# A change to a kernel

A Trainium2 kernel in Tile for eight cores. Each change is traced through the code before it is run; then its result is given, and at the end why.

## The inputs

From the reference program:

~~~python
kernel_name = 'mk_xattn_seq_d2_seqx_r4_da6764'
~~~

The reference program's inputs, by name, type and shape, before any split over the cores:

~~~text
x: bfloat16 [8, 512, 256]
ctx_768: bfloat16 [8, 64, 192]
L0_xattn_ln1_w: bfloat16 [256]
L0_xattn_ln1_b: bfloat16 [256]
L0_xattn_ln2_w: bfloat16 [192]
L0_xattn_ln2_b: bfloat16 [192]
L0_xattn_ln3_w: bfloat16 [256]
L0_xattn_ln3_b: bfloat16 [256]
L0_xattn_Wq: bfloat16 [256, 256]
L0_xattn_Wkv: bfloat16 [192, 512]
L0_xattn_Wproj: bfloat16 [256, 256]
L0_xattn_bproj: bfloat16 [256]
L0_xattn_W1: bfloat16 [256, 1024]
L0_xattn_b1: bfloat16 [1024]
L0_xattn_W2: bfloat16 [1024, 256]
L0_xattn_b2: bfloat16 [256]
L1_xattn_Wq1: bfloat16 [256, 1024]
L1_xattn_Wk1: bfloat16 [256, 1024]
L1_xattn_Wv1: bfloat16 [256, 1024]
L1_xattn_Wo1: bfloat16 [1024, 256]
L1_xattn_bo1: bfloat16 [256]
L1_xattn_Wq2: bfloat16 [256, 1024]
L1_xattn_Wk2: bfloat16 [192, 1024]
L1_xattn_Wv2: bfloat16 [192, 1024]
L1_xattn_Wo2: bfloat16 [1024, 256]
L1_xattn_bo2: bfloat16 [256]
L1_xattn_Wp: bfloat16 [256, 2048]
L1_xattn_bp: bfloat16 [2048]
L1_xattn_Wf: bfloat16 [1024, 256]
L1_xattn_bf: bfloat16 [256]
L1_xattn_g1: bfloat16 [256]
L1_xattn_b1: bfloat16 [256]
L1_xattn_g2: bfloat16 [256]
L1_xattn_b2: bfloat16 [256]
L1_xattn_g3: bfloat16 [256]
L1_xattn_b3: bfloat16 [256]
~~~

## The kernel

This version passes the check below. Parts that the changes do not touch are left out, as marked.

~~~python
from types import SimpleNamespace
from concourse import mybir
from concourse.libnrt import (
    PhysicalAddress,
    get_dma_mask_from_physical,
    logical_to_physical_core_id,
)
from concourse.masks import make_identity
BF = mybir.dt.bfloat16
F32 = mybir.dt.float32
AF = mybir.ActivationFunctionType
ALU = mybir.AluOpType
AX = mybir.AxisListType
CORES = ("core_a", "core_b", "hbm")
# ... lines 15 to 21 stand in the diff
    return {"x": (CORES, None, None), "ctx_768": (CORES, None, None)}
def run(gen):
    for _ in gen:
        pass
def steps(gen, n):
    for _ in range(n):
        if next(gen, "end") == "end":
            return False
    return True
def seq(*gens):
    for g in gens:
        yield from g
def call(f, *a):
    f(*a)
    yield
def weave(a, b, ratio=1.0):
    acc = 0.0
    for _ in a:
        acc += ratio
        n, acc = int(acc), acc - int(acc)
        steps(b, n)
        yield
    yield from b
def kernel(tc, ins, outs):
    nc = tc.nc
    out = outs[0]
    pe, act, dve, pool, sp = nc.tensor, nc.scalar, nc.vector, nc.gpsimd, nc.sync
    with (
        tc.sbuf_pool(name="const", bufs=1) as cp,
        tc.sbuf_pool(name="w", bufs=1) as wp,
        tc.sbuf_pool(name="work", bufs=1) as sb,
        tc.sbuf_pool(name="small", bufs=4) as sm,
        tc.psum_pool(name="psum", bufs=1) as pp,
        tc.manual_schedule(engines={mybir.EngineType.Pool, mybir.EngineType.SP}),
    ):
        def ps(kind, which, shape, dt=F32):
            tag = kind + str(which)
            return pp.tile(shape, dt, name=tag, tag=tag)
        mhalf = cp.tile([128, 4], F32, name="mhalf")
        dve.memset(mhalf[:], -0.5)
        warm = cp.tile([128, 1], F32, name="warm")
        act.activation(warm[:], mhalf[:, 0:1], AF.Exp)
        ident = cp.tile([128, 128], BF, name="ident")
        make_identity(nc, ident[:])
        mask = cp.tile([128, 8], BF, name="mask")
        dve.memset(mask[:], 1.0)
        pool.affine_select(out=mask[:], in_=mask[:], pattern=[[-16, 8]], compare_op=ALU.is_ge, fill=0.0, base=0, channel_multiplier=1)
        pool.affine_select(out=mask[:], in_=mask[:], pattern=[[16, 8]], compare_op=ALU.is_ge, fill=0.0, base=15, channel_multiplier=-1)
        ones = cp.tile([128, 1], BF, name="ones")
        dve.memset(ones[:], 1.0)
        x_in = sb.tile([128, NC, D], BF, name="x_in")
        xv = ins["x"][0, :, :].rearrange("(c p) d -> p c d", p=128)
        ctx = sb.tile([64, 192], BF, name="ctx")
        v2rows = cp.tile([4, 96], BF, name="v2rows")
        vec_groups = (
            (("L0_xattn_ln1_w", 2), ("L0_xattn_ln1_b", 2)),
            (("L0_xattn_ln3_w", 2), ("L0_xattn_ln3_b", 2), ("L0_xattn_b1", 8), ("L1_xattn_g1", 2), ("L1_xattn_b1", 2)),
            (("L1_xattn_g2", 2), ("L1_xattn_b2", 2), ("L1_xattn_g3", 2), ("L1_xattn_b3", 2), ("L1_xattn_bp", 16)),
        )
        vrows, vtile, vcol = [], [], {}
        for gi, group in enumerate(vec_groups):
# ... lines 83 to 89 left out
        def load_vec(name):
            gi, r, k = vcol[name]
            sp.dma_start(out=vrows[gi][r:r + k, :], in_=ins[name][:].rearrange("(r p) -> r p", p=128))
# ... lines 93 to 95 left out
        def load_w(name, p):
# ... lines 97 to 99 left out
            sp.dma_start(out=t[:], in_=src[:, :].rearrange("(k p) m -> p k m", p=p))
            return t
        bias_bc = {}
        def load_bc(name):
            t = cp.tile([128, D], BF, name="bb_" + name)
            sp.dma_start(out=t[:], in_=ins[name][None, :].to_broadcast([128, D]))
            bias_bc[name] = t
        sp.dma_start(out=x_in[:, 0:2], in_=xv[:, 0:2])
        sp.dma_start(out=ctx[:], in_=ins["ctx_768"][0, :, :])
        load_vecs(0)
        sp.dma_start(out=x_in[:, 2:4], in_=xv[:, 2:4])
        sp.dma_start(out=v2rows[0:2, :], in_=ins["L0_xattn_ln2_w"][:].rearrange("(r p) -> r p", p=96))
        sp.dma_start(out=v2rows[2:4, :], in_=ins["L0_xattn_ln2_b"][:].rearrange("(r p) -> r p", p=96))
        Wkv = load_w("L0_xattn_Wkv", 96)
        Wq = load_w("L0_xattn_Wq", 128)
        Wproj = load_w("L0_xattn_Wproj", 128)
        load_bc("L0_xattn_bproj")
        W1 = load_w("L0_xattn_W1", 128)
        load_vecs(1)
        load_bc("L0_xattn_b2")
        W2 = load_w("L0_xattn_W2", 128)
        Wk2 = load_w("L1_xattn_Wk2", 96)
        Wq2 = load_w("L1_xattn_Wq2", 128)
        load_bc("L1_xattn_bo1")
        Wk1 = load_w("L1_xattn_Wk1", 128)
        Wq1 = load_w("L1_xattn_Wq1", 128)
        Wv1 = load_w("L1_xattn_Wv1", 128)
        load_vecs(2)
        Wv2 = load_w("L1_xattn_Wv2", 96)
        Wo1 = load_w("L1_xattn_Wo1", 128)
        load_bc("L1_xattn_bo2")
        Wo2 = load_w("L1_xattn_Wo2", 128)
        load_bc("L1_xattn_bf")
        Wp = load_w("L1_xattn_Wp", 128)
        Wf = load_w("L1_xattn_Wf", 128)
        vbd0 = cp.tile([128, 8, 34], BF, name="vbd0")
        dve.memset(vbd0[:], 0.0)
        dve.memset(vbd0[0:64, :, 16:17], 1.0)
        dve.memset(vbd0[64:128, :, 33:34], 1.0)
        vbd2 = cp.tile([128, 8, 130], BF, name="vbd2")
        dve.memset(vbd2[:], 0.0)
        dve.memset(vbd2[0:64, :, 64:65], 1.0)
        dve.memset(vbd2[64:128, :, 129:130], 1.0)
        kbd2 = sb.tile([128, 8, 128], BF, name="kbd2")
        dve.memset(kbd2[:], 0.0)
        def build_vecs(gi, which):
            n = vrows[gi].shape[0]
            t = ps("m", which, [128, n], BF)
            pe.transpose(t[:], vrows[gi][:], ident[0:n, 0:n])
            dve.tensor_copy(vtile[gi][:], t[:])
        def col(name, i):
            gi, r, _ = vcol[name]
            return vtile[gi][:, r + i:r + i + 1]
        def rows_norm(dst, src, n, npart):
            st = sm.tile([npart, n, 6], F32, name="st", tag="st%d" % npart)
            mv = sm.tile([npart, n, 2], F32, name="mv", tag="mv%d" % npart)
            rs = sm.tile([npart, n], F32, name="rs", tag="rs%d" % npart)
            for c in range(n):
                dve.bn_stats(st[:, c], src(c))
                dve.bn_aggr(mv[:, c], st[:, c])
            dve.tensor_scalar(out=rs[:], in0=mv[:, :, 1], scalar1=EPS, scalar2=None, op0=ALU.add)
# ... lines 161 to 188 stand in the diff
                yield
        def token_tile(name, tag, bufs):
            return sb.tile([128, NC, D], F32, name=name, tag=tag, bufs=bufs)
        def feat_tile(name, n, tag, bufs):
            return sb.tile([128, n, T], BF, name=name, tag=tag, bufs=bufs)
        yT = sb.tile([96, 2, 2, 64], BF, name="yT")
        cT = sb.tile([96, 2, 2, 64], BF, name="cT")
        kbd0 = sb.tile([128, 2, 8, 64], BF, name="kbd0")
        vecs2 = cp.tile([96, 4], F32, name="vecs2")
        def ctx_branch():
            v2ps = ps("o", 1, [96, 4], BF)
            pe.transpose(v2ps[:], v2rows[:], ident[0:4, 0:4])
            dve.tensor_copy(vecs2[:], v2ps[:])
            yn = sb.tile([64, 192], BF, name="yn")
            rows_norm(lambda c: yn[:], lambda c: ctx[:], 1, 64)
            cps = ps("m", 1, [96, 2, 2, 64], BF)
            for k in range(2):
                pe.transpose(cps[:, 0, k], yn[:, k * 96:(k + 1) * 96], ident[0:64, 0:64])
                pe.transpose(cps[:, 1, k], ctx[:, k * 96:(k + 1) * 96], ident[0:64, 0:64])
            yield
            for k in range(2):
                act.activation(yT[:, k], cps[:, 0, k][:, None, :].to_broadcast([96, 2, 64]), AF.Identity, bias=vecs2[:, 2 + k:3 + k], scale=vecs2[:, k:k + 1])
            for r in range(2):
                act.copy(cT[:, :, r], cps[:, 1])
            yield
            kps = ps("s", 1, [128, 2, 64])
            for m in range(2):
                for k in range(2):
                    pe.matmul(kps[:, m], lhsT=Wkv[:, k, m * 128:(m + 1) * 128], rhs=yT[:, k, 0], start=k == 0, stop=k == 1)
            for m in range(2):
                dve.tensor_tensor(
                    out=kbd0[:, m],
                    in0=kps[:, m][:, None, :].to_broadcast([128, 8, 64]),
                    in1=mask[:][:, :, None].to_broadcast([128, 8, 64]),
                    op=ALU.mult,
                )
            yield
            vp0 = ps("o", 1, [128, 8, 2, 16])
            for k in range(2):
                pe.matmul(vp0[:].rearrange("p a b c -> p (a b c)"), lhsT=yT[:, k].rearrange("p a b -> p (a b)"), rhs=Wkv[:, k, 256:512], start=k == 0, stop=k == 1)
            act.copy(vbd0[0:64, :, 0:16], vp0[0:64, :, 0])
            act.copy(vbd0[64:128, :, 17:33], vp0[64:128, :, 1])
            yield
        Mx = cp.tile([128, 2, 8, 128], BF, name="Mx")
        WqT = sb.tile([128, 8, D], BF, name="WqT", tag="P", bufs=3)
        def fold_keys(w):
            kp2 = ps("s", w, [128, 8, 64])
            for m in range(8):
                for k in range(2):
                    pe.matmul(kp2[:, m], lhsT=Wk2[:, k, m * 128:(m + 1) * 128], rhs=cT[:, k, 0], start=k == 0, stop=k == 1)
            act.copy(kbd2[0:64, :, 0:64], kp2[0:64])
            dve.tensor_copy(kbd2[64:128, :, 64:128], kp2[64:128])
        def fold_wq(w, m):
            wt = ps("s", w, [128, 4, D], BF)
            for u in range(4):
                for k in range(2):
                    pe.transpose(wt[:, u, k * 128:(k + 1) * 128], Wq2[:, k, (m + u) * 128:(m + u + 1) * 128], ident[:])
            act.copy(WqT[:, m:m + 2], wt[:, 0:2])
            dve.tensor_copy(WqT[:, m + 2:m + 4], wt[:, 2:4])
        def fold_mx(w, m):
            mp = ps("s", w, [128, 2, 4, 128])
            for k in range(2):
                for u in range(4):
                    pe.matmul(mp[:, k, u], lhsT=WqT[:, m + u, k * 128:(k + 1) * 128], rhs=kbd2[:, m + u], start=True, stop=True)
            act.copy(Mx[:, 0, m:m + 4], mp[:, 0])
            dve.tensor_copy(Mx[:, 1, m:m + 4], mp[:, 1])
        def fold_v(w):
            vp2 = ps("s", w, [128, 2, 4, 2, 64])
            for h in range(2):
                for k in range(2):
                    pe.matmul(vp2[:, h].rearrange("p a b c -> p (a b c)"), lhsT=cT[:, k].rearrange("p a b -> p (a b)"), rhs=Wv2[:, k, h * 512:(h + 1) * 512], start=k == 0, stop=k == 1)
                act.copy(vbd2[0:64, 4 * h:4 * h + 4, 0:64], vp2[0:64, h, :, 0])
                dve.tensor_copy(vbd2[64:128, 4 * h:4 * h + 4, 65:129], vp2[64:128, h, :, 1])
        rden = cp.tile([128, 3, 64], F32, name="rden")
        flag = cp.tile([1, 1], mybir.dt.int32, name="flag")
        mybad = cp.tile([128, 2], BF, name="mybad")
        allbad = cp.tile([128, 8, 2], BF, name="allbad")
        def check_range():
            cl = sm.tile([128, 3, 64], F32, name="cl", tag="cl", bufs=1)
            bad = sm.tile([128, 1], F32, name="bad", tag="bad", bufs=1)
            dve.tensor_scalar(out=cl[:], in0=rden[:], scalar1=1e-20, scalar2=1e20, op0=ALU.max, op1=ALU.min)
            dve.tensor_tensor(out=cl[:], in0=cl[:], in1=rden[:], op=ALU.not_equal)
            dve.tensor_reduce(out=bad[:], in_=cl[:], op=ALU.max, axis=AX.XY)
            dve.tensor_copy(mybad[:], bad[:].to_broadcast([128, 2]))
        def count_bad():
            fp = ps("m", 0, [1, 16])
            pe.matmul(fp[:], lhsT=ones[:], rhs=allbad[:].rearrange("p r f -> p (r f)"), start=True, stop=True)
            n = sm.tile([1, 1], F32, name="nbad", tag="nbad", bufs=1)
            dve.tensor_reduce(out=n[:], in_=fp[:], op=ALU.add, axis=AX.X)
            dve.tensor_copy(flag[:], n[:])
        def shifted_exp(terms, g, scale, dst):
            s = ps("s", 0, [128, 512])
            w = 512 // len(terms)
            for i, pairs in enumerate(terms):
                for k, (l, r) in enumerate(pairs):
                    pe.matmul(s[:, i * w:(i + 1) * w], lhsT=l, rhs=r, start=k == 0, stop=k == len(pairs) - 1)
            sv = s[:].rearrange("p (g k) -> p g k", g=g)
            mx = sm.tile([128, g], F32, name="mx", tag="mx", bufs=1)
            dve.tensor_reduce(out=mx[:], in_=sv, op=ALU.max, axis=AX.X)
            sd = sm.tile([128, 512], F32, name="sd", tag="sd", bufs=1)
            dve.tensor_tensor(out=sd[:].rearrange("p (g k) -> p g k", g=g), in0=sv, in1=mx[:][:, :, None].to_broadcast([128, g, 512 // g]), op=ALU.subtract)
            pb = sm.tile([128, 512], BF, name="pb", tag="pb", bufs=1)
            act.activation(pb[:], sd[:], AF.Exp, scale=scale)
            tp = ps("s", 1, [128, 4, 128], BF)
            for b in range(4):
                pe.transpose(tp[:, b], pb[:, b * 128:(b + 1) * 128], ident[:])
            if len(dst.shape) == 4:
                dve.tensor_copy(dst, tp[:].rearrange("p (a b) q -> p a b q", b=2))
# ... lines 297 to 307 stand in the diff
            P0 = feat_tile("P0", 8, "Px", 1)
            oT0 = feat_tile("oT0", 2, "oT0", 2)
            xTa = feat_tile("xTa", 2, "xT", 3)
# ... lines 311 to 342 stand in the diff
                    dve.reciprocal(r, o[:, :, 16])
                    on = sm.tile([128, 16, 16], BF, name="on0", tag="on0")
                    dve.tensor_tensor(out=on[:], in0=o[:, :, 0:16], in1=r[:, :, None].to_broadcast([128, 16, 16]), op=ALU.mult)
# ... lines 346 to 353 stand in the diff
            xTb = feat_tile("xTb", 2, "xT", 3)
            hT = feat_tile("hT", 8, "hT", 1)
# ... lines 356 to 368 stand in the diff
            res2 = token_tile("res2", "res", 2)
            xTc = feat_tile("xTc", 2, "xT", 3)
            qT = feat_tile("qT", 8, "qT", 2)
            kT = feat_tile("kT", 8, "qT", 2)
            oT = feat_tile("oT", 8, "oT", 2)
            v1 = sb.tile([128, NC, 16, 65], BF, name="v1", tag="v1")
# ... lines 375 to 388 stand in the diff
                    pe.matmul(v[:].rearrange("p a b -> p (a b)"), lhsT=xTc[:, k, c * 128:(c + 1) * 128], rhs=Wv1[:, k, g * 512:(g + 1) * 512], start=k == 0, stop=k == 1)
                if eng is act:
                    act.copy(v1[:, c, 8 * g:8 * g + 8, 0:64], v[:])
# ... lines 392 to 427 stand in the diff
                    P = scores(m, h)
                    yield
                    for e in extra.get(m, ()):
                        e()
                        yield
                    if prev is not None:
                        pv(m - 1, h, prev)
                        yield
                    prev = P
                pv(7, h, prev)
                yield
            x4 = token_tile("x4", "xo", 2)
            res3 = token_tile("res3", "res", 2)
            xTd = feat_tile("xTd", 2, "xT", 3)
            P2 = feat_tile("P2", 8, "Px", 1)
            oT2 = feat_tile("oT2", 8, "oT", 2)
            def ln_g2(h):
# ... lines 445 to 489 stand in the diff
                yield from out_proj(x4, oT2, Wo2, 8, res3, h)
            res4 = token_tile("res4", "res", 2)
            xTe = feat_tile("xTe", 2, "xT", 3)
            hT2 = feat_tile("hT2", 8, "hT", 1)
# ... lines 494 to 517 stand in the diff
        ov = out[:, :, :].rearrange("r (c p) d -> p c r d", p=128)
        every = sb.tile([128, NC, 8, D], BF, name="every")
        def again():
# ... lines 521 to 543 stand in the diff
                    cc.remote_dma_broadcast_einops(every[:, c], yo[:, c], remote_sem=cc.sems[c], repeat="R p f -> S p R f")
                for c in range(NC):
                    cc.wait_inc(cc.sems[c], 16, acquire=[every[:, c]])
            for c in range(NC):
                sp.dma_start(out=ov[:, c], in_=every[:, c])
        f = stages(False)
# ... lines 550 to 557 stand in the diff
        steps(B, 1)
        steps(ctxg, 1)
        steps(A, 1)
        run(ctxg)
        steps(A, 2)
        steps(B, 2)
        build_vecs(1, 1)
        steps(A, 2)
        steps(B, 2)
        steps(A, 2)
        fold_keys(0)
        steps(A, 1)
        steps(B, 2)
        fold_wq(0, 0)
        steps(A, 1)
        steps(A, 1)
        steps(B, 2)
        steps(A, 1)
        steps(B, 1)
        steps(A, 2)
        fold_wq(1, 4)
        steps(B, 1)
        steps(A, 1)
        steps(B, 2)
        steps(A, 1)
# ... lines 583 to 590 stand in the diff
            for g in range(2):
                f.proj_v(c, g, "mo"[g], 0, (act, dve)[g])
        steps(B, 1)
        fold_mx(0, 0)
        fold_mx(1, 4)
        fold_v(0)
# ... lines 597 to 617 stand in the diff
                me = arm.pa.phys
                dst = logical_to_physical_core_id(arm.logical - rank, arm.node_id_4, trn_type="TRN2")
                pa = PhysicalAddress.from_phys(dst)
                mask = get_dma_mask_from_physical(me, dst)
                cc.remote_dma(every[:, c, rank], yo[:, c], remote_sem=cc.sems[c], pid=pa.pnc, routing_id=arm.pa.rid, dma_engine_mask=mask)
# ... lines 623 to 647 stand in the diff
~~~

## The check

Each version is built for the chip and then run in the instruction-level simulator with its race detector on. The run must end, and the outputs must be finite and agree with the reference within bounds. A version can fail by a data race, a semaphore race, a deadlock, NaN or inf, wrong values, a read of memory that it has not written, or a refusal by the build. The simulator fills memory that was never written with NaN and refuses most reads of bytes that still belong to an earlier tile. Tile gives a tile its slot at its first write; tiles of one tag take their slots in the order in which the code first writes them, while other ready work may be reordered; a deadlock over slots is found when the kernel is built.

## Change 1, to the kernel above

~~~diff
--- before.py
+++ after.py
@@ -15,7 +15,6 @@
 GROUP = [list(range(8))]
 EPS = 1e-5
 T = 512
-H = 256
 NC = 4
 D = 256
 def input_shard_spec():
@@ -161,28 +160,30 @@
             pool.tensor_tensor(out=rs[:], in0=rs[:], in1=mhalf[0:npart, 0:n], op=ALU.pow)
             for c in range(n):
                 dve.tensor_scalar(out=dst(c), in0=src(c), scalar1=mv[:, c, 0:1], scalar2=rs[:, c:c + 1], op0=ALU.subtract, op1=ALU.mult)
-        def toks(h):
-            return slice(h * H, (h + 1) * H)
+        class Group:
+            def __init__(self, c0, n, w):
+                self.c0, self.n, self.w, self.W = c0, n, w, n * 128
+                self.chunks = range(c0, c0 + n)
+                self.toks = slice(c0 * 128, (c0 + n) * 128)
         def layernorm_T(x, xT, h, gname, bname, after=None):
-            xn = sm.tile([128, 2, D], BF, name="xn", tag="xn", bufs=2)
-            rows_norm(lambda c: xn[:, c], lambda c: x[:, 2 * h + c], 2, 128)
+            xn = sm.tile([128, h.n, D], BF, name="xn", tag="xn", bufs=3)
+            rows_norm(lambda c: xn[:, c], lambda c: x[:, h.c0 + c], h.n, 128)
             if after is not None:
                 after()
             yield
-            tp = ps("m", h, [128, 2, H], BF)
-            for c in range(2):
+            tp = ps("m", h.w, [128, 2, h.W], BF)
+            for c in range(h.n):
                 for k in range(2):
                     pe.transpose(tp[:, k, c * 128:(c + 1) * 128], xn[:, c, k * 128:(k + 1) * 128], ident[:])
-            act.activation(xT[:, 0, toks(h)], tp[:, 0], AF.Identity, bias=col(bname, 0), scale=col(gname, 0))
-            dve.tensor_scalar(out=xT[:, 1, toks(h)], in0=tp[:, 1], scalar1=col(gname, 1), scalar2=col(bname, 1), op0=ALU.mult, op1=ALU.add)
+            act.activation(xT[:, 0, h.toks], tp[:, 0], AF.Identity, bias=col(bname, 0), scale=col(gname, 0))
+            dve.tensor_scalar(out=xT[:, 1, h.toks], in0=tp[:, 1], scalar1=col(gname, 1), scalar2=col(bname, 1), op0=ALU.mult, op1=ALU.add)
             yield
         def residual(res, x, h, bias):
-            for c in (2 * h, 2 * h + 1):
+            for c in h.chunks:
                 pool.tensor_tensor(out=res[:, c], in0=x[:, c], in1=bias_bc[bias][:], op=ALU.add)
         def out_proj(xo, lhsT, W, nk, res, h):
-            for u in range(2):
-                c = 2 * h + u
-                y = ps("om"[u], h, [128, D])
+            for c in h.chunks:
+                y = ps("om"[(c - h.c0) % 2], h.w, [128, D])
                 for k in range(nk):
                     pe.matmul(y[:], lhsT=lhsT[:, k, c * 128:(c + 1) * 128], rhs=W[:, k, :], start=k == 0, stop=k == nk - 1)
                 dve.tensor_tensor(out=xo[:, c], in0=y[:], in1=res[:, c], op=ALU.add)
@@ -297,11 +298,17 @@
             else:
                 dve.tensor_copy(dst, tp[:])
         last = {}
+        GA, GB = Group(0, 2, 0), Group(2, 2, 1)
+        G1, G2 = Group(2, 1, 1), Group(3, 1, 0)
         def stages(safe):
             def inv(i, o, n):
                 if safe:
                     return sm.tile([128, n], F32, name="rs%d" % i, tag="rs%d" % i)[:]
                 return rden[:, i, o:o + n]
+            def inv1(h, m):
+                if safe:
+                    return sm.tile([128, h.n, 2], F32, name="rs1", tag="rs1")[:]
+                return rden[:, 1].rearrange("p (c m u) -> p c m u", c=NC, m=8)[:, h.c0:h.c0 + h.n, m]
             x1 = token_tile("x1", "xo", 2)
             res0 = token_tile("res0", "res", 2)
             qT0 = feat_tile("qT0", 2, "oT0", 2)
@@ -311,32 +318,31 @@
             def ln1(h):
                 yield from layernorm_T(x_in, xTa, h, "L0_xattn_ln1_w", "L0_xattn_ln1_b")
             def l0_attn(h):
-                q = ps("m", h, [128, 2, H])
+                q = ps("m", h.w, [128, 2, h.W])
                 for m in range(2):
                     for k in range(2):
-                        pe.matmul(q[:, m], lhsT=Wq[:, k, m * 128:(m + 1) * 128], rhs=xTa[:, k, toks(h)], start=k == 0, stop=k == 1)
-                dve.tensor_copy(qT0[:, 0, toks(h)], q[:, 0])
-                act.copy(qT0[:, 1, toks(h)], q[:, 1])
+                        pe.matmul(q[:, m], lhsT=Wq[:, k, m * 128:(m + 1) * 128], rhs=xTa[:, k, h.toks], start=k == 0, stop=k == 1)
+                dve.tensor_copy(qT0[:, 0, h.toks], q[:, 0])
+                act.copy(qT0[:, 1, h.toks], q[:, 1])
                 residual(res0, x_in, h, "L0_xattn_bproj")
                 yield
                 if safe:
-                    for c in (2 * h, 2 * h + 1):
+                    for c in h.chunks:
                         cs = slice(c * 128, c * 128 + 128)
                         for m in range(2):
                             shifted_exp([[(qT0[:, m, cs], kbd0[:, m].rearrange("p a b -> p (a b)"))]], 8, 0.25, P0[:, 4 * m:4 * m + 4, cs])
                 for j in range(0, 0 if safe else 8, 4):
-                    s = ps("s", h, [128, 4, H])
+                    s = ps("s", h.w, [128, 4, h.W])
                     for u in range(4):
                         m, o = (j + u) // 4, ((j + u) % 4) * 2
-                        pe.matmul(s[:, u], lhsT=kbd0[:, m, o:o + 2].rearrange("p a b -> p (a b)"), rhs=qT0[:, m, toks(h)], start=True, stop=True)
-                    act.activation(P0[:, j:j + 4, toks(h)], s[:], AF.Exp, scale=0.25)
-                    if h and j:
+                        pe.matmul(s[:, u], lhsT=kbd0[:, m, o:o + 2].rearrange("p a b -> p (a b)"), rhs=qT0[:, m, h.toks], start=True, stop=True)
+                    act.activation(P0[:, j:j + 4, h.toks], s[:], AF.Exp, scale=0.25)
+                    if h is GB and j:
                         act.activation(warm[:], P0[:, 7, T - 1:T], AF.Gelu)
                     yield
-                otp = ps("m", h, [128, 2, H], BF)
-                for u in range(2):
-                    c = 2 * h + u
-                    o = ps("o", h, [128, 16, 17])
+                otp = ps("m", h.w, [128, 2, h.W], BF)
+                for u, c in enumerate(h.chunks):
+                    o = ps("o", h.w, [128, 16, 17])
                     for j in range(8):
                         pe.matmul(o[:, 2 * j:2 * j + 2].rearrange("p a b -> p (a b)"), lhsT=P0[:, j, c * 128:(c + 1) * 128], rhs=vbd0[:, j], start=True, stop=True)
                     r = inv(0, c * 16, 16)
@@ -346,8 +352,8 @@
                     for k in range(2):
                         pe.transpose(otp[:, k, u * 128:(u + 1) * 128], on[:, 8 * k:8 * k + 8].rearrange("p a b -> p (a b)"), ident[:])
                     yield
-                act.copy(oT0[:, 0, toks(h)], otp[:, 0])
-                dve.tensor_copy(oT0[:, 1, toks(h)], otp[:, 1])
+                act.copy(oT0[:, 0, h.toks], otp[:, 0])
+                dve.tensor_copy(oT0[:, 1, h.toks], otp[:, 1])
                 yield from out_proj(x1, oT0, Wproj, 2, res0, h)
             x2 = token_tile("x2", "xo", 2)
             res1 = token_tile("res1", "res", 2)
@@ -356,13 +362,13 @@
             def ln3(h):
                 yield from layernorm_T(x1, xTb, h, "L0_xattn_ln3_w", "L0_xattn_ln3_b", lambda: residual(res1, x1, h, "L0_xattn_b2"))
             def l0_ffn(h):
-                hp = ps("s", h, [128, 4, H])
+                hp = ps("s", h.w, [128, 4, h.W])
                 for m in range(0, 8, 4):
                     for u in range(4):
                         for k in range(2):
-                            pe.matmul(hp[:, u], lhsT=W1[:, k, (m + u) * 128:(m + u + 1) * 128], rhs=xTb[:, k, toks(h)], start=k == 0, stop=k == 1)
+                            pe.matmul(hp[:, u], lhsT=W1[:, k, (m + u) * 128:(m + u + 1) * 128], rhs=xTb[:, k, h.toks], start=k == 0, stop=k == 1)
                     for u in range(4):
-                        act.activation(hT[:, m + u, toks(h)], hp[:, u], AF.Gelu, bias=col("L0_xattn_b1", m + u))
+                        act.activation(hT[:, m + u, h.toks], hp[:, u], AF.Gelu, bias=col("L0_xattn_b1", m + u))
                     yield
                 yield from out_proj(x2, hT, W2, 8, res1, h)
             x3 = token_tile("x3", "xo", 2)
@@ -375,14 +381,14 @@
             def ln_g1(h):
                 yield from layernorm_T(x2, xTc, h, "L1_xattn_g1", "L1_xattn_b1", lambda: residual(res2, x2, h, "L1_xattn_bo1"))
             def proj_pair(dst, W, m, h, kind, w, eng):
-                q = ps(kind, w, [128, 2, H])
+                q = ps(kind, w, [128, 2, h.W])
                 for u in range(2):
                     for k in range(2):
-                        pe.matmul(q[:, u], lhsT=W[:, k, (m + u) * 128:(m + u + 1) * 128], rhs=xTc[:, k, toks(h)], start=k == 0, stop=k == 1)
+                        pe.matmul(q[:, u], lhsT=W[:, k, (m + u) * 128:(m + u + 1) * 128], rhs=xTc[:, k, h.toks], start=k == 0, stop=k == 1)
                 if eng is act:
-                    act.copy(dst[:, m:m + 2, toks(h)], q[:])
+                    act.copy(dst[:, m:m + 2, h.toks], q[:])
                 else:
-                    dve.tensor_copy(dst[:, m:m + 2, toks(h)], q[:])
+                    dve.tensor_copy(dst[:, m:m + 2, h.toks], q[:])
             def proj_v(c, g, kind, w, eng):
                 v = ps(kind, w, [128, 8, 64])
                 for k in range(2):
@@ -392,36 +398,38 @@
                 else:
                     dve.tensor_copy(v1[:, c, 8 * g:8 * g + 8, 0:64], v[:])
             def scores(m, h):
-                P = sb.tile([128, 2, 2, 2, H], BF, name="P", tag="P", bufs=3)
+                P = sb.tile([128, 2, 4, h.W], BF, name="P", tag="P", bufs=3)
                 if safe:
-                    for c in range(2):
-                        qs = slice((2 * h + c) * 128, (2 * h + c + 1) * 128)
+                    for c in h.chunks:
+                        cs = slice((c - h.c0) * 128, (c - h.c0 + 1) * 128)
                         for u in range(2):
                             r = slice(64 * u, 64 * u + 64)
-                            shifted_exp([[(qT[r, m, qs], kT[r, m, :])]], 1, 0.125, P[:, :, u, :, c * 128:(c + 1) * 128])
-                for kk in range(0 if safe else 2):
-                    s = ps("s", kk, [128, 2, 2, H])
-                    for kc in range(2):
+                            shifted_exp([[(qT[r, m, c * 128:c * 128 + 128], kT[r, m, :])]], 1, 0.125, P[:, u, :, cs])
+                    return P
+                nk = 512 // h.W
+                for kk in range(4 // nk):
+                    s = ps("s", kk if h.n == 2 else m % 2, [128, 2, nk, h.W])
+                    for kc in range(nk):
                         for u in range(2):
                             r = slice(64 * u, 64 * u + 64)
-                            kcol = (2 * kk + kc) * 128
-                            pe.matmul(s[:, u, kc], lhsT=kT[r, m, kcol:kcol + 128], rhs=qT[r, m, toks(h)], start=True, stop=True)
-                    last["exp"] = act.activation(P[:, kk], s[:], AF.Exp, scale=0.125)
+                            kcol = (nk * kk + kc) * 128
+                            pe.matmul(s[:, u, kc], lhsT=kT[r, m, kcol:kcol + 128], rhs=qT[r, m, h.toks], start=True, stop=True)
+                    last["exp"] = act.activation(P[:, :, nk * kk:nk * kk + nk], s[:], AF.Exp, scale=0.125)
                 return P
             def pv(m, h, P):
-                on = sm.tile([128, 2, 2, 64], BF, name="on1", tag="on1", bufs=2)
-                o = ps("o", h, [128, 2, 2, 65])
-                for c in range(2):
+                on = sm.tile([128, h.n, 2, 64], BF, name="on1", tag="on1", bufs=2)
+                o = ps("o", h.w, [128, h.n, 2, 65])
+                for c in range(h.n):
                     for u in range(2):
                         for kc in range(4):
-                            pe.matmul(o[:, c, u], lhsT=P[:, kc // 2, u, kc % 2, c * 128:(c + 1) * 128], rhs=v1[:, kc, 2 * m + u], start=kc == 0, stop=kc == 3)
-                r = inv(1, (h * 8 + m) * 4, 4).rearrange("p (a b) -> p a b", b=2)
+                            pe.matmul(o[:, c, u], lhsT=P[:, u, kc, c * 128:(c + 1) * 128], rhs=v1[:, kc, 2 * m + u], start=kc == 0, stop=kc == 3)
+                r = inv1(h, m)
                 dve.reciprocal(r, o[:, :, :, 64])
-                dve.tensor_tensor(out=on[:], in0=o[:, :, :, 0:64], in1=r[:, :, :, None].to_broadcast([128, 2, 2, 64]), op=ALU.mult)
-                tp = ps("m", h, [128, H], BF)
-                for c in range(2):
+                dve.tensor_tensor(out=on[:], in0=o[:, :, :, 0:64], in1=r[:, :, :, None].to_broadcast([128, h.n, 2, 64]), op=ALU.mult)
+                tp = ps("m", h.w, [128, h.W], BF)
+                for c in range(h.n):
                     pe.transpose(tp[:, c * 128:(c + 1) * 128], on[:, c].rearrange("p a b -> p (a b)"), ident[:])
-                dve.tensor_copy(oT[:, m, toks(h)], tp[:])
+                dve.tensor_copy(oT[:, m, h.toks], tp[:])
             def self_attn(h, extra):
                 prev = None
                 for m in range(8):
@@ -445,45 +453,47 @@
                 yield from layernorm_T(x3, xTd, h, "L1_xattn_g2", "L1_xattn_b2", lambda: residual(res3, x3, h, "L1_xattn_bo2"))
             def cross_attn(h):
                 if safe:
-                    for c in (2 * h, 2 * h + 1):
+                    for c in h.chunks:
                         cs = slice(c * 128, c * 128 + 128)
                         for m in range(0, 8, 4):
                             shifted_exp([[(xTd[:, k, cs], Mx[:, k, m + u]) for k in range(2)] for u in range(4)], 8, 0.125, P2[:, m:m + 4, cs])
-                for m in range(0, 0 if safe else 8, 4):
-                    s = ps("s", h, [128, 4, H])
-                    for u in range(4):
+                nm = 1024 // h.W
+                for m in range(0, 0 if safe else 8, nm):
+                    s = ps("s", h.w, [128, nm, h.W])
+                    for u in range(nm):
                         for k in range(2):
-                            pe.matmul(s[:, u], lhsT=Mx[:, k, m + u], rhs=xTd[:, k, toks(h)], start=k == 0, stop=k == 1)
-                    act.activation(P2[:, m:m + 4, toks(h)], s[:], AF.Exp, scale=0.125)
+                            pe.matmul(s[:, u], lhsT=Mx[:, k, m + u], rhs=xTd[:, k, h.toks], start=k == 0, stop=k == 1)
+                    act.activation(P2[:, m:m + nm, h.toks], s[:], AF.Exp, scale=0.125)
                     yield
-                for u in range(2):
-                    c = 2 * h + u
+                for c in h.chunks:
                     on = sm.tile([128, 16, 64], BF, name="on2", tag="on2", bufs=2)
-                    if h and not safe:
-                        o = ps("s", u, [128, 16, 64])
-                        d = ps("o", u, [128, 16])
+                    wide = h is G2 and not safe
+                    if wide:
+                        o = ps("s", 1, [128, 16, 64])
+                        d = ps("o", h.w, [128, 16])
                         for j in range(8):
-                            pe.matmul(o[:, 2 * j:2 * j + 2].rearrange("p a b -> p (a b)"), lhsT=P2[:, j, c * 128:(c + 1) * 128], rhs=vbd2[:, j].rearrange("p (a b) -> p a b", b=65)[:, :, 0:64], start=True, stop=True)
-                            pe.matmul(d[:, 2 * j:2 * j + 2], lhsT=P2[:, j, c * 128:(c + 1) * 128], rhs=vbd2[:, j].rearrange("p (a b) -> p a b", b=65)[:, :, 64], start=True, stop=True)
+                            v = vbd2[:, j].rearrange("p (a b) -> p a b", b=65)
+                            pe.matmul(o[:, 2 * j:2 * j + 2].rearrange("p a b -> p (a b)"), lhsT=P2[:, j, c * 128:(c + 1) * 128], rhs=v[:, :, 0:64], start=True, stop=True)
+                            pe.matmul(d[:, 2 * j:2 * j + 2], lhsT=P2[:, j, c * 128:(c + 1) * 128], rhs=v[:, :, 64], start=True, stop=True)
                         r = inv(2, c * 16, 16)
                         dve.reciprocal(r, d[:])
                         for j0 in (0, 8):
                             dve.tensor_tensor(out=on[:, j0:j0 + 8], in0=o[:, j0:j0 + 8], in1=r[:, j0:j0 + 8][:, :, None].to_broadcast([128, 8, 64]), op=ALU.mult)
                         yield
-                    for j0, n in () if h and not safe else ((0, 3), (3, 3), (6, 2)):
-                        o = ps("o", h, [128, 6, 65])
+                    for j0, n in () if wide else ((0, 3), (3, 3), (6, 2)):
+                        o = ps("o", h.w, [128, 6, 65])
                         for j in range(n):
                             pe.matmul(o[:, 2 * j:2 * j + 2].rearrange("p a b -> p (a b)"), lhsT=P2[:, j0 + j, c * 128:(c + 1) * 128], rhs=vbd2[:, j0 + j], start=True, stop=True)
                         r = inv(2, c * 16 + 2 * j0, 2 * n)
                         dve.reciprocal(r, o[:, 0:2 * n, 64])
                         dve.tensor_tensor(out=on[:, 2 * j0:2 * j0 + 2 * n], in0=o[:, 0:2 * n, 0:64], in1=r[:, :, None].to_broadcast([128, 2 * n, 64]), op=ALU.mult)
                         yield
-                    tp = ps("m", h, [128, 8, 128], BF)
+                    tp = ps("m", h.w, [128, 8, 128], BF)
                     for k in range(8):
                         pe.transpose(tp[:, k], on[:, 2 * k:2 * k + 2].rearrange("p a b -> p (a b)"), ident[:])
-                    if h:
-                        act.copy(oT2[:, 0:4, c * 128:(c + 1) * 128], tp[:, 0:4])
-                        dve.tensor_copy(oT2[:, 4:8, c * 128:(c + 1) * 128], tp[:, 4:8])
+                    if wide:
+                        dve.tensor_copy(oT2[:, 0:4, c * 128:(c + 1) * 128], tp[:, 0:4])
+                        act.copy(oT2[:, 4:8, c * 128:(c + 1) * 128], tp[:, 4:8])
                     else:
                         act.copy(oT2[:, :, c * 128:(c + 1) * 128], tp[:])
                     yield
@@ -494,24 +504,23 @@
             def ln_g3(h):
                 yield from layernorm_T(x4, xTe, h, "L1_xattn_g3", "L1_xattn_b3", lambda: residual(res4, x4, h, "L1_xattn_bf"))
             def geglu(h):
-                g = ps("s", h, [128, 4, H])
-                for m in range(0, 8, 4):
-                    gs = sm.tile([128, 4, H], BF, name="gs", tag="gs", bufs=2)
-                    for u in range(4):
+                nm, na = 1024 // h.W, 512 // h.W
+                g = ps("s", h.w, [128, nm, h.W])
+                for m in range(0, 8, nm):
+                    gs = sm.tile([128, nm, h.W], BF, name="gs", tag="gs", bufs=2)
+                    for u in range(nm):
                         for k in range(2):
-                            pe.matmul(g[:, u], lhsT=Wp[:, k, 1024 + (m + u) * 128:1024 + (m + u + 1) * 128], rhs=xTe[:, k, toks(h)], start=k == 0, stop=k == 1)
-                    for u in range(4):
+                            pe.matmul(g[:, u], lhsT=Wp[:, k, 1024 + (m + u) * 128:1024 + (m + u + 1) * 128], rhs=xTe[:, k, h.toks], start=k == 0, stop=k == 1)
+                    for u in range(nm):
                         act.activation(gs[:, u], g[:, u], AF.Gelu, bias=col("L1_xattn_bp", 8 + m + u))
                     yield
-                    for v in range(0, 4, 2):
-                        a = ps("mo"[v // 2], h, [128, 2, H])
-                        for w in range(2):
-                            u = v + w
+                    for v in range(0, nm, na):
+                        a = ps("mo"[v // na % 2], h.w, [128, na, h.W])
+                        for w in range(na):
                             for k in range(2):
-                                pe.matmul(a[:, w], lhsT=Wp[:, k, (m + u) * 128:(m + u + 1) * 128], rhs=xTe[:, k, toks(h)], start=k == 0, stop=k == 1)
-                        for w in range(2):
-                            u = v + w
-                            dve.scalar_tensor_tensor(out=hT2[:, m + u, toks(h)], in0=a[:, w], scalar=col("L1_xattn_bp", m + u), in1=gs[:, u], op0=ALU.add, op1=ALU.mult)
+                                pe.matmul(a[:, w], lhsT=Wp[:, k, (m + v + w) * 128:(m + v + w + 1) * 128], rhs=xTe[:, k, h.toks], start=k == 0, stop=k == 1)
+                        for w in range(na):
+                            dve.scalar_tensor_tensor(out=hT2[:, m + v + w, h.toks], in0=a[:, w], scalar=col("L1_xattn_bp", m + v + w), in1=gs[:, v + w], op0=ALU.add, op1=ALU.mult)
                         yield
             return SimpleNamespace(**locals())
         yo = sb.tile([128, NC, D], BF, name="yo")
@@ -521,23 +530,23 @@
             g = stages(True)
             dve.memset(g.v1[:, :, :, 64:65], 1.0)
             for stage in (g.ln1, g.l0_attn, g.ln3, g.l0_ffn, g.ln_g1):
-                for h in range(2):
+                for h in (GA, GB):
                     run(stage(h))
-            for h in range(2):
+            for h in (GA, GB):
                 for m in range(0, 8, 2):
                     g.proj_pair(g.kT, Wk1, m, h, "m", 0, dve)
                     g.proj_pair(g.qT, Wq1, m, h, "m", 1, dve)
             for c in range(NC):
                 for v in range(2):
                     g.proj_v(c, v, "m", v, dve)
-            for h in range(2):
+            for h in (GA, GB):
                 run(g.self_attn(h, {}))
-            for h in range(2):
+            for h in (GA, GB):
                 run(out_proj(g.x3, g.oT, Wo1, 8, g.res2, h))
             for stage in (g.ln_g2, g.cross_attn, g.ln_g3, g.geglu):
-                for h in range(2):
+                for h in (GA, GB):
                     run(stage(h))
-            for h in range(2):
+            for h in (GA, GB):
                 run(out_proj(yo, g.hT2, Wf, 8, g.res4, h))
             with tc.collective(replica_groups=GROUP, shared_outs=[every[:]], sems=NC) as cc:
                 for c in range(NC):
@@ -550,8 +559,8 @@
         dve.memset(f.v1[:, :, :, 64:65], 1.0)
         build_vecs(0, 0)
         ctxg = ctx_branch()
-        A = seq(f.ln1(0), f.l0_attn(0), f.ln3(0), f.l0_ffn(0), f.ln_g1(0))
-        B = seq(f.ln1(1), f.l0_attn(1), f.ln3(1), f.l0_ffn(1), f.ln_g1(1))
+        A = seq(f.ln1(GA), f.l0_attn(GA), f.ln3(GA), f.l0_ffn(GA), f.ln_g1(GA))
+        B = seq(f.ln1(GB), f.l0_attn(GB), f.ln3(GB), f.l0_ffn(GB), f.ln_g1(GB))
         steps(A, 1)
         steps(ctxg, 1)
         steps(A, 1)
@@ -583,8 +592,8 @@
         build_vecs(2, 0)
         steps(B, 2)
         for i, m in enumerate(range(0, 8, 2)):
-            f.proj_pair(f.kT, Wk1, m, 0, "mo"[i % 2], 0, act)
-            f.proj_pair(f.qT, Wq1, m, 0, "om"[i % 2], 0, dve)
+            f.proj_pair(f.kT, Wk1, m, GA, "mo"[i % 2], 0, act)
+            f.proj_pair(f.qT, Wq1, m, GA, "om"[i % 2], 0, dve)
             if i == 0:
                 steps(B, 1)
         for c in range(2):
@@ -597,21 +606,30 @@
         run(A)
         run(B)
         pool.memset(every[:], 0.0)
-        f.proj_pair(f.kT, Wk1, 0, 1, "m", 1, act)
+        f.proj_pair(f.kT, Wk1, 0, GB, "m", 1, act)
         for c in (2, 3):
             f.proj_v(c, 0, "o", 1, dve)
         extraA = {
-            0: [lambda: f.proj_pair(f.kT, Wk1, 2, 1, "m", 1, dve)],
-            1: [lambda: f.proj_pair(f.qT, Wq1, 0, 1, "o", 1, dve)],
-            2: [lambda: f.proj_pair(f.kT, Wk1, 4, 1, "m", 1, dve)],
+            0: [lambda: f.proj_pair(f.kT, Wk1, 2, GB, "m", 1, dve)],
+            1: [lambda: f.proj_pair(f.qT, Wq1, 0, GB, "o", 1, dve)],
+            2: [lambda: f.proj_pair(f.kT, Wk1, 4, GB, "m", 1, dve)],
             3: [lambda c=c: f.proj_v(c, 1, "om"[c % 2], 1, dve) for c in (2, 3)],
-            4: [lambda: f.proj_pair(f.kT, Wk1, 6, 1, "m", 1, dve)],
-            5: [lambda: f.proj_pair(f.qT, Wq1, 2, 1, "o", 1, dve)],
-            6: [lambda: f.proj_pair(f.qT, Wq1, 4, 1, "m", 1, dve)],
-            7: [lambda: f.proj_pair(f.qT, Wq1, 6, 1, "o", 1, dve)],
+            4: [lambda: f.proj_pair(f.kT, Wk1, 6, GB, "m", 1, dve)],
+            5: [lambda: f.proj_pair(f.qT, Wq1, 2, GB, "o", 1, dve)],
+            6: [lambda: f.proj_pair(f.qT, Wq1, 4, GB, "m", 1, dve)],
+            7: [lambda: f.proj_pair(f.qT, Wq1, 6, GB, "o", 1, dve)],
         }
-        run(f.self_attn(0, extraA))
-        run(weave(f.self_attn(1, {}), seq(out_proj(f.x3, f.oT, Wo1, 8, f.res2, 0), f.ln_g2(0), f.cross_attn(0), f.ln_g3(0)), 1.2))
+        def post(h):
+            yield from out_proj(f.x3, f.oT, Wo1, 8, f.res2, h)
+            yield from f.ln_g2(h)
+            yield from f.cross_attn(h)
+            yield from f.ln_g3(h)
+        def final(h):
+            yield from f.geglu(h)
+            yield from out_proj(yo, f.hT2, Wf, 8, f.res4, h)
+        run(f.self_attn(GA, extraA))
+        run(weave(f.self_attn(G1, {}), post(GA), 1.0))
+        run(weave(f.self_attn(G2, {}), post(G1), 0.8))
         def send(cc, c):
             for arm in tc.SwitchCoreId([mybir.EngineType.Pool], n=512):
                 rank = arm.logical % 8
@@ -623,25 +641,25 @@
                 if rank == 0:
                     cc.wait_inc(cc.sems[c], 4 * 16 + 4 * 8, acquire=[every[:, c]])
         with tc.collective(replica_groups=GROUP, shared_outs=[every[:], allbad[:]], sems=NC + 1) as cc:
-            run(out_proj(f.x3, f.oT, Wo1, 8, f.res2, 1))
-            run(f.ln_g2(1))
             with tc.issue_after(last["exp"].ins):
-                run(f.geglu(0))
-            run(f.cross_attn(1))
+                p2 = post(G2)
+                steps(p2, 3)
+                run(f.geglu(GA))
+                run(p2)
             check_range()
-            run(f.ln_g3(1))
             cc.remote_dma_broadcast_einops(allbad[:], mybad[:], remote_sem=cc.sems[NC], repeat="R p f -> S p R f")
-            run(out_proj(yo, f.hT2, Wf, 8, f.res4, 0))
+            run(out_proj(yo, f.hT2, Wf, 8, f.res4, GA))
             for c in (0, 1):
                 send(cc, c)
                 sp.dma_start(out=ov[:, c], in_=every[:, c])
-            run(f.geglu(1))
-            run(out_proj(yo, f.hT2, Wf, 8, f.res4, 1))
+            run(final(G1))
+            send(cc, 2)
+            sp.dma_start(out=ov[:, 2], in_=every[:, 2])
+            run(final(G2))
             cc.wait_inc(cc.sems[NC], 16, acquire=[allbad[:]])
             count_bad()
-            for c in (2, 3):
-                send(cc, c)
-                sp.dma_start(out=ov[:, c], in_=every[:, c])
+            send(cc, 3)
+            sp.dma_start(out=ov[:, 3], in_=every[:, 3])
         bad = nc.values_load(flag[:], min_val=0, max_val=2048)
         with tc.If(bad > 0):
             again()
~~~

### Trace

1. Hunks in order.
   - `H` is removed.
   - `Group(c0, n, w)` replaces the half index. `layernorm_T` gets `xn` with `bufs=3`. `out_proj` walks `h.chunks`, with PSUM tags "m"/"o" plus `h.w`.
   - GA, GB, G1 and G2 are defined, and `inv1` views `rden`.
   - `l0_attn`, `l0_ffn` and `proj_pair` take widths from `h.W`.
   - `scores` and `pv` reshape `P` to `[128, 2, 4, W]`. One-chunk groups use tag `s(m%2)`.
   - `cross_attn` gets `nm`, and only G2 is `wide`. `geglu` gets `nm` and `na`.
   - The driver splits the second half into G1 (chunk 2, w=1) and G2 (chunk 3, w=0). It weaves `post(GA)` with attention G1 and `post(G1)` with attention G2. The collective block is reordered, and chunks 2 and 3 are sent separately.

2. `H` leftovers: does any printed line still use it? `toks` is gone and every printed `[.., H]` became `h.W`. Lines 83-99 are weight loads and are left out. No printed use remains.

3. PSUM shapes.
   - GA: the `scores` tile is 2·2·256·4 = 4096 bytes. For G1, `nk=4` and one trip gives 2·4·128·4 = 4096.
   - `s[:, u]` is 2048 bytes in both, so the two row tiles (partitions 0-63 and 64-127) write different banks. That matters because the Trainium skill's PSUM page says different row tiles may not share a bank at the same time.
   - `cross_attn` for G1: `nm=8`, 8·128·4 = 4096 bytes, with each matmul of 128 columns inside one bank.
   - `geglu` for G1: `na=4`, so `a` is 2048 bytes, one bank. `v` = 0 and 4 give "m" and "o". GA keeps `nm=4, na=2`.
   - Tags s0, s1 at two banks and m0, m1, o0, o1 at one make eight banks.

4. Indices.
   - `P[:, :, nk*kk:nk*kk+nk]`: GA trip 0 covers 0:2 and trip 1 covers 2:4. G1 covers 0:4. `pv` reads `P[:, u, kc, ...]` for kc 0..3, all written.
   - `inv1` splits 64 as 4·8·2. For chunk 3, m=7 it takes columns 62 and 63. Over GA, G1 and G2 all 64 columns are written before `check_range()`.
   - The safe path passes a four-dimensional slice only in the 8-row calls. In `scores`, `P[:, u, :, cs]` is `[128, 4, 128]`, so `shifted_exp` takes its `else`, whose shape matches `tp`.

5. SBUF tags that live across the new order: is a slot needed before its old tile is finished?
   - "xo": x1, x2, x3, x4 with two slots. x4 takes x2's slot, and x2's last readers are `ln_g1` and its residual for GB, finished by `run(B)`. That is free in time.
   - "xT", three slots: xTe takes xTb's slot, last read in `l0_ffn`. Free.
   - "res", two slots: written in the order res0, res1, res2, res3, res4. When res4 is first written, the two slots hold res2 and res3. This one needs following.

6. Who must finish before res4 has a slot?
   - The first write of res4 is `residual(res4, x4, GA, ...)` inside `ln_g3(GA)`, a `pool.tensor_tensor`.
   - res2 is read by `out_proj(f.x3, f.oT, Wo1, 8, f.res2, h)` for GA, G1 and G2. The G2 read, `res[:, 3]`, comes in `post(G2)`, after self attention of G2. A tile is released only after all its accessors, so no smaller part of res2 frees the slot.
   - res3 is freed later still, at the second `out_proj` of G2.
   - So the Pool instruction for res4 waits for `out_proj(x3, ..., G2)`.

7. Did the earlier code have the same wait? It also wrote res4 in `ln_g3(0)` ahead of `out_proj(..., f.res2, 1)`. There, that `out_proj` depended on no Pool work behind the blocked write: `self_attn(1)` and `out_proj` use PE, ACT and DVE. The next Pool compute, in `ln_g2(1)`, came after it. The wait was long but could be met.

8. What stands behind the res4 write on Pool now? The context has `tc.manual_schedule(engines={Pool, SP})`, so Pool keeps code order. `post(GA)` is wholly traced before `post(G1)`: the first weave ends with `yield from b`. The next Pool instruction is therefore the `pool.tensor_tensor(... op=ALU.pow)` in `rows_norm` of `ln_g2(G1)`. It is stuck behind the res4 write.

9. Does self attention of G2 need anything from `ln_g2(G1)`? Not by data. By slots it must be checked.
   - Run `weave(f.self_attn(G2, {}), post(G1), 0.8)`. Yields of `a`: 1 scores m0, 2 scores m1, 3 pv0, 4 scores m2, 5 pv1, 6 scores m3, 7 pv2, 8 scores m4, 9 pv3, 10 scores m5, up to 16 for pv7.
   - Cumulative `b` steps are 0, 1, 2, 3, 4 at yields 1 to 5; rounding could shift the fourth to yield 6.
   - `post(G1)` step 1 is `out_proj`, steps 2 and 3 are `ln_g2`, and step 4 is `cross_attn`'s `s = ps("s", h.w, [128, nm, h.W])`, tag s1, since G1 has w=1.
   - `scores` for G2 uses `m % 2`, so m=5 and m=7 (and m=3 unless rounding delays the step) take tag s1 after that tile in code order.

10. The cycle:
   - the s1 tile of `scores(5, G2)` is first written after the s1 tile of `cross_attn(G1)`;
   - that tile's matmuls read `xTd[:, k, h.toks]`, made from `xn`, which needs `rs` from the Pool pow of `ln_g2(G1)`;
   - the pow follows the res4 write on Pool;
   - the res4 write needs res2's slot, hence `out_proj(x3, ..., G2)`;
   - that reads `oT[:, k, 384:512]` for k = 0..7, including k=5 and k=7 from `pv` of G2, which need `scores(5, G2)`.

   Could reordering of other ready work break it? No: one link is Pool's fixed order and another is the order of first writes in a tag with `bufs=1`. The build cannot place either instruction.

11. Remaining places, briefly.
   - `steps(p2, 3)` stops after `ln_g2(G2)` with no open PSUM tile, so `geglu(GA)` may take s0, m0 and o0.
   - `issue_after` points at the last G2 exp, which is earlier in the code, so it adds no backward edge.
   - The semaphores `cc.sems[c]` keep one send and one wait per chunk, in the order 0, 1, 2, 3.
   - `count_bad()` uses m0 between `final(G2)` and the send, with nothing open.

12. Weighing: shapes, banks and indices hold. The tag "res" with two slots is too few for three residual tiles alive at once, now that G1's layernorm on Pool sits between the first write of res4 and the last read of res2. The cycle does not depend on timing, so a deadlock over slots at build time is forecast, met before any simulated value could be wrong.

Verdict before the run: it deadlocks (chance of passing: 5 in 100).

### Result

The version deadlocked.

~~~text
concourse.bass_interp.DeadlockException: Deadlock detected!
Tile res4_236 (needed by I-1469, InstTensorTensor from kernel.py::183) is waiting for a slot of tag 'res' of pool 'work' (bufs=2); all of that tag's slots are held by res2_225, res3_232.
Tile s0_1691 (needed by I-1692, InstMatmult from kernel.py::416) is waiting for a slot of tag 's0' (without tag= or offset=, a tile's tag is its name) of pool 'psum' (bufs=1); all of that tag's slots are held by s0_1618.
If the tiles on a line above must be live at the same time, raise bufs= for their tag or give some of them another tag.
Core 0, ins I-1470, InstTensorTensor from kernel.py::183 deadlocked waiting for instruction I-1469, InstTensorTensor from kernel.py::183 to start in instruction I-1470
Core 0, ins I-1532, InstTensorTensor from kernel.py::160 deadlocked waiting for instruction I-1470, InstTensorTensor from kernel.py::183 to start in instruction I-1532
Core 0, ins I-1533, InstTensorScalarPtr from kernel.py::162 deadlocked waiting for instruction I-1532, InstTensorTensor from kernel.py::160 to complete in instruction I-1533
Core 0, ins I-1534, InstTensorTensor from kernel.py::183 deadlocked waiting for instruction I-1532, InstTensorTensor from kernel.py::160 to start in instruction I-1534
Core 0, ins I-1547, InstMatmult from kernel.py::177 deadlocked waiting for instruction I-1533, InstTensorScalarPtr from kernel.py::162 to complete in instruction I-1547
Core 0, ins I-1548, InstMatmult from kernel.py::177 deadlocked waiting for instruction I-1533, InstTensorScalarPtr from kernel.py::162 to complete in instruction I-1548
Core 0, ins I-1548, InstMatmult from kernel.py::177 deadlocked waiting for instruction I-1547, InstMatmult from kernel.py::177 to start in instruction I-1548
Core 0, ins I-1549, InstActivation from kernel.py::178 deadlocked waiting for instruction I-1548, InstMatmult from kernel.py::177 to complete in instruction I-1549
[cut]
~~~

## Trying a fix

Steps 6 to 10 found it: res4_236 (I-1469) wants a 'res' slot held by res2_225 and res3_232, and I-1532, the pow, queues behind it; s0_1691 is a consequence. The repair can put res4's first write after res2's last read; `geglu(GA)` already stands there, without another buffer.

~~~diff
--- before.py
+++ after.py
@@ -503,6 +503,7 @@
             hT2 = feat_tile("hT2", 8, "hT", 1)
             def ln_g3(h):
-                yield from layernorm_T(x4, xTe, h, "L1_xattn_g3", "L1_xattn_b3", lambda: residual(res4, x4, h, "L1_xattn_bf"))
+                yield from layernorm_T(x4, xTe, h, "L1_xattn_g3", "L1_xattn_b3")
             def geglu(h):
+                residual(res4, x4, h, "L1_xattn_bf")
                 nm, na = 1024 // h.W, 512 // h.W
                 g = ps("s", h.w, [128, nm, h.W])
~~~

After `steps(p2, 3)` the last read of res2 has been traced, so `geglu(GA)` can give res4 its slot, and nothing that read needs stands behind the write on Pool. Every `out_proj(yo, ...)` still follows its residual, in `again` too. No memory is added. The risk is that residuals of G1 and G2 now follow sends on Pool, or that the first deadlock hid another fault. Chance of passing: 86 in 100.

The patched version passed the check.

The run confirms that the deadlock is gone and that no second fault fails this check; it does not test the edits one by one, and the patched version was not run on a chip. The patch cures the fault. It gives up res4's early residual, beside `ln_g3`. A third slot for tag 'res' at its five `token_tile` calls would be another place, at 4096 bytes per partition, most of which would first have to be freed elsewhere.

## Why change 1 failed

The deciding rule is the code's manual order on Pool, from `tc.manual_schedule`, together with a slot held until its tile's last reader. Before the change that reader depended on no Pool work behind the blocked write: `ln_g2(1)` came after it. The split put the layernorm of G1 on Pool in between, and through the PSUM tag s1 G2's attention came to depend on it.

On a chip. The build stops while the instructions are being ordered, so no program exists and nothing reaches a chip.

The trace in hindsight. The forecast of a deadlock was right. Steps 5 to 10 decided it, and the patched version, which changes only where res4 is first written, passes.

Step 2 is false in "Lines 83-99 are weight loads": 83 to 89 follow `for gi, group in enumerate(vec_groups):`, `load_vec` is printed, and the step rests partly on left-out lines.

Step 4 is false in "passes a four-dimensional slice only in the 8-row calls": no printed call of the changed version passes one; P0, P2 and P slices there all have three dimensions.

Step 9's doubt "unless rounding delays the step" closes by arithmetic: the sum at yield 5 is just above 1, so `cross_attn` starts at yield 5, before scores m=3. Step 10 names m=5, but m=3 blocks first. The wait on s0 is then likely that of scores m=6 for m=4, whose exp waits its turn to write `P` behind m=3.

To carry over. When a split lets more stages overlap, count the tiles of each tag alive at the first write of the newest one. If that write sits on a manually ordered engine, check whether the old tile's last reader depends on the work behind it, by data or through the slots of another tag.
